# A change to a kernel

A Trainium2 kernel in raw Bass. Each change is traced through the code before it is run; then its result is given, and at the end why.

## The inputs

From the reference program:

~~~python
kernel_name = 'mk_flamingo_gated_d1_seqx_r4_ea1c3d'
~~~

The reference program's inputs, by name, type and shape:

~~~text
x: float32 [8, 256, 512]
ctx_2048: float32 [8, 256, 512]
g_xattn: float32 [1]
g_ffn: float32 [1]
L0_ffn_w1: float32 [2048, 512]
L0_ffn_b1: float32 [2048]
L0_ffn_w2: float32 [512, 2048]
L0_ffn_b2: float32 [512]
~~~

## The kernel

This version passes the check below. Parts that the changes do not touch are left out, as marked.

~~~python
from contextlib import ExitStack
import concourse.bass as bass
from concourse import mybir
F32 = mybir.dt.float32
BF16 = mybir.dt.bfloat16
F16 = mybir.dt.float16
ACT = mybir.ActivationFunctionType
ALU = mybir.AluOpType
AX = mybir.AxisListType
P = 128
B, S, D = 8, 256, 512
H, HD = 16, 32
INNER = 2048
NT = S // P
NC = D // P
NI = INNER // P
NN = INNER // 512
PAIRS = H // 2
GROUPS = H // 4
# ... lines 20 to 26 stand in the diff
BIAS = 9
CREDIT = 1
EPS_LN = 1e-5
EPS_RMS = 1e-6
EPS_Q = 1e-5
QMAX = 127.0
ROUND16 = 1536.0
class Batch:
    def __init__(self, n, half, parity):
        self.n, self.half, self.par = n, half, parity
def hold(eng, passed, sem, value):
    eng.wait_ge(sem, value)
    if not isinstance(value, int):
        eng.sem_inc(passed, 1)
class Chain:
    def __init__(self, eng, passed, sem):
        self.passed = passed
        self.eng, self.sem, self.base, self.count = eng, sem, 0, 0
# ... lines 45 to 50 left out
    def hold(self):
        hold(self.eng, self.passed, self.sem, self.base + self.count)
    def link(self, ins):
        self.mark(ins)
        self.hold()
def pipeline(eng, step, chain=None):
    step(Batch(0, 0, 0), attn=True, ffn=False, prep=True)
    rounds = (B - 2) // 2
    before = chain.count if chain else 0
    with eng.Fori(0, rounds) as i:
        if chain:
            chain.base, chain.count = chain.per_round * i + before, 0
        step(Batch(2 * i + 1, i, 1), attn=True, ffn=True, prep=True)
        step(Batch(2 * i + 2, i + 1, 0), attn=True, ffn=True, prep=True)
# ... lines 65 to 68 left out
    step(Batch(B - 1, (B - 1) // 2, 1), attn=True, ffn=True, prep=False)
    step(Batch(B, B // 2, 0), attn=False, ffn=True, prep=False)
def build(nc, x, ctxT, ctx, g_xattn, g_ffn, w1T, b1, w2T, b2, out):
    with ExitStack() as stack:
        def sb(name, shape, dt=F32):
            return stack.enter_context(nc.sbuf_tensor(name, shape, dt))
        def sem(name):
            return stack.enter_context(nc.semaphore(name))
# ... lines 77 to 79 left out
        ones_f = sb("ones_f", [P, P])
# ... lines 81 to 90 left out
        w2_sign = sb("w2_sign", [P, NI, D], F16)
        mag_part = sb("mag_part", [P, 2, 4])
        mag = sb("mag", [P, 2])
# ... lines 94 to 99 left out
        k_stack = [sb(f"k_stack{i}", [P, H, S], F16) for i in range(2)]
        q_stack = [sb(f"q_stack{i}", [P, H, S], F16) for i in range(2)]
# ... lines 102 to 112 left out
        kh = sb("kh", [P, NC, S], F16)
        kl = sb("kl", [P, NC, S], F16)
        qh = sb("qh", [P, NC, S], F16)
        ql = sb("ql", [P, NC, S], F16)
# ... lines 117 to 150 left out
        hT = [sb(f"hT{t}", [P, NI, P], F16) for t in range(NT)]
        y_out = [sb(f"y_out{t}", [P, D]) for t in range(NT)]
        ps_s = [stack.enter_context(nc.psum_tensor(f"ps_s{i}", [P, 2, 512], F32)) for i in range(2)]
        ps_q = [stack.enter_context(nc.psum_tensor(f"ps_q{i}", [P, 2, S], F32)) for i in range(2)]
        ps_f = [stack.enter_context(nc.psum_tensor(f"ps_f{i}", [P, 512], F32)) for i in range(2)]
        maxT_ps = ps_s[1][0:2 * H, 0, CAUSAL:512].bitcast(F16)
        mag_ps = ps_f[0][:, 0:2]
# ... lines 158 to 168 left out
        mag_added = sem("mag_added")
        mag_spread = sem("mag_spread")
        b1_split = sem("b1_split")
        b1_placed = sem("b1_placed")
        scales_made = sem("scales_made")
        b2_done = sem("b2_done")
        x_loaded = [sem(f"x_loaded{i}") for i in range(2)]
# ... lines 176 to 183 stand in the diff
        rstd_ready = sem("rstd_ready")
        xn_ready = sem("xn_ready")
        q_turned = sem("q_turned")
        qh_ready = sem("qh_ready")
        ql_ready = sem("ql_ready")
        k_amax_ready = sem("k_amax_ready")
        k_top_ready = sem("k_top_ready")
        k_scale_ready = sem("k_scale_ready")
        kh_ready = sem("kh_ready")
        kl_ready = sem("kl_ready")
        scores_ready = sem("scores_ready")
        scores_used = sem("scores_used")
# ... lines 196 to 198 left out
        shifted_ready = sem("shifted_ready")
# ... lines 200 to 202 left out
        oT_ready = sem("oT_ready")
# ... lines 204 to 223 left out
        y_done = sem("y_done")
        passed = {e: sem(f"passed_{e}") for e in ("sp", "pool", "dve")}
        dve_order = sem("dve_order")
        pool_order = sem("pool_order")
        block = stack.enter_context(nc.Block())
# ... lines 229 to 231 left out
        out_d = out.rearrange("b (t p) d -> b t p d", p=P)
# ... lines 233 to 235 left out
        def _(sp):
            def load(b):
                n, half, par = b.n, b.half, b.par
                if not isinstance(n, int) or n >= 2:
                    hold(sp, passed['sp'], mid_ready, GROUPS * (n - 1))
                sp.dma_start(x_in[par][:], x_d[n]).then_inc(x_loaded[par], 16)
                if not isinstance(n, int) or n >= 1:
                    hold(sp, passed['sp'], kl_ready, n)
                sp.dma_start(kT[:], kT_d[n]).then_inc(k_loaded, 16)
# ... lines 245 to 271 stand in the diff
            sp.dma_start(b1_rest[:], b1.to_broadcast((BIAS, INNER))).then_inc(small_loaded, 16)
            sp.dma_start(b2_row[:], b2.to_broadcast((P, D))).then_inc(small_loaded, 16)
# ... lines 274 to 281 stand in the diff
                sp.dma_start(b1_parts[rows], b1_part[part - 1][rows]).then_inc(b1_placed, 16)
            def load_weights(pieces):
                for piece in pieces:
                    if piece >= 2:
                        hold(sp, passed['sp'], w_signed, piece - 1)
                        hold(sp, passed['sp'], w_summed, piece - 1)
# ... lines 288 to 290 left out
                        dst = dst.rearrange("p (i n) -> p i n", i=4)
                    sp.dma_start(dst, src).then_inc(w_loaded[piece % 2], 16)
            def step(b, attn, ffn, prep):
                nxt = Batch(b.n + 1, b.half + b.par, 1 - b.par)
                if prep:
                    load(nxt)
# ... lines 297 to 310 stand in the diff
        @block.gpsimd
        def _(pool):
            order = Chain(pool, passed['pool'], pool_order)
            order.link(pool.memset(minus_half[:], -0.5))
            for m in (ident_f, ident_b, ident_h):
                order.link(pool.memset(m[:], 0.0))
# ... lines 317 to 321 left out
            order.link(pool.memset(q_stack[1][0:2 * H], 0.0))
            for first in (0, H):
                order.link(pool.affine_select(
                    out=q_stack[1][0:2 * H], in_=q_stack[1][0:2 * H], pattern=[[-1, H], [0, S]],
                    compare_op=ALU.not_equal, fill=1.0, base=-first, channel_multiplier=1))
            pool.sem_inc(pick_made, 1)
            order.link(pool.memset(minus_one[:], -1.0))
            pool.memset(ones_f[:], 1.0).then_inc(consts_made, 1)
            pool.memset(v_aug[:], 1.0).then_inc(consts_made, 1)
            order.link(pool.memset(minus_half[:], -0.5))
            def copy_v(b):
                hold(pool, passed['pool'], v_loaded, 16 * (b.n + 1))
                if isinstance(b.n, int) and b.n == 0:
                    pool.wait_ge(consts_made, 6)
                    hold(pool, passed['pool'], tanh_done, 1)
                else:
                    hold(pool, passed['pool'], pv_ready, PAIRS * b.n)
                pool.tensor_scalar(v_aug[:, :, :, 0:HD], v_in[:], tanhs[:, 0:1], 0.0,
                                   ALU.mult, ALU.add).then_inc(v_ready, 1)
            def norm1(n):
                hold(pool, passed['pool'], stats_q, n + 1)
                pool.tensor_tensor(rstd_q[:], var_q[:], minus_half[:], ALU.pow).then_inc(rstd_ready, 1)
            def reduce_k(n):
                hold(pool, passed['pool'], k_amax_ready, n + 1)
                pool.partition_all_reduce(k_top[:], k_amax[:], P,
                                          bass.bass_isa.ReduceOp.max).then_inc(k_top_ready, 1)
# ... lines 348 to 354 stand in the diff
            norm1(0)
            k_high(Batch(0, 0, 0))
            def rms_h(f, t):
                at = slice(t, t + 1)
                hold(pool, passed['pool'], ssq_done, NT * f + t + 1)
                order.link(pool.tensor_scalar(w_h[:, at], ssq[:, at], 1.0, INNER * EPS_RMS,
                                              ALU.mult, ALU.add))
                order.link(pool.tensor_tensor(gain_h[:, at], w_h[:, at], minus_half[:, 0:1], ALU.pow))
                hold(pool, passed['pool'], amax_h_ready, NT * f + t + 1)
# ... lines 364 to 372 left out
            def scale_y(n):
                hold(pool, passed['pool'], stats_y, n + 1)
                pool.tensor_tensor(gain_y[:], w_y[:], minus_half[:], ALU.pow).then_inc(gain_y_ready, 1)
                hold(pool, passed['pool'], lim_y_ready, n + 1)
                if isinstance(n, int) and n == 0:
# ... lines 378 to 388 left out
            def add_b2(f, par):
                if isinstance(f, int) and f == 0:
                    pool.wait_ge(b2_done, 1)
                hold(pool, passed['pool'], y_int_ready, NT * (f + 1))
                pool.tensor_tensor(x_mid[par][:], x_mid[par][:],
                                   b2_gated[:, None, :].to_broadcast((P, NT, D)),
                                   ALU.add).then_inc(mid_gated, 1)
            def step(b, attn, ffn, prep):
                n, f = b.n, b.n - 1
                nxt = Batch(n + 1, b.half + b.par, 1 - b.par)
                def mask_probs(p):
                    hold(pool, passed['pool'], exp_done, PAIRS * n + p + 1)
                    for j in range(2):
                        diag = pT[p % 4][:, j, :].rearrange("p (s q) -> p s q", q=P)[:, 0::2, :]
                        last = pool.affine_select(out=diag, in_=diag, pattern=[[0, 2], [1, P]],
                                                  compare_op=ALU.is_ge, fill=0.0, base=0,
                                                  channel_multiplier=-1)
                    last.then_inc(probs_ready, 1)
                def add_residual(g):
                    hold(pool, passed['pool'], att_ready, GROUPS * n + g + 1)
                    if g == 0:
                        hold(pool, passed['pool'], x_loaded[b.par], 16 * (b.half + 1))
                    cols = slice(g * P, (g + 1) * P)
                    pool.tensor_tensor(x_mid[b.par][:, :, cols], x_in[b.par][:, :, cols],
                                       att[:, :, cols], ALU.add).then_inc(mid_ready, 1)
                def round_tile(t):
                    rms_h(f, t)
# ... lines 416 to 435 stand in the diff
                    mask_probs(7)
                    add_residual(2)
                    add_residual(3)
                    scale_y(n)
            order.per_round = 2 * POOL_LINKS
            pipeline(pool, step, order)
        @block.scalar
        def _(act):
            act.wait_ge(small_loaded, 64)
            act.activation(tanhs[:], gates[:], ACT.Tanh).then_inc(tanh_done, 1)
            def q_high(b):
# ... lines 447 to 453 stand in the diff
            q_high(Batch(0, 0, 0))
            def step(b, attn, ffn, prep):
                n, f = b.n, b.n - 1
                def sign(piece):
                    act.wait_ge(w_loaded[piece % 2], 16 * (piece // 2 + 1))
                    dst = w1_sign[:, piece, :] if piece < 4 else \
                        w2_sign[:, 4 * (piece - 4):4 * (piece - 3), :].rearrange("p i n -> p (i n)")
                    act.activation(dst, h[piece % 2][:], ACT.Sign).then_inc(w_signed, 1)
                def turn_y(t):
                    act.wait_ge(y_turned, NT * f + t + 1)
                    act.activation(yT[:, :, t, :], ps_f[t][:, 0:256].bitcast(F16)
                                   .rearrange("p (c q) -> p c q", q=P), ACT.Copy,
                                   bias=-ROUND16).then_inc(yT_ready, 1)
# ... lines 467 to 475 left out
                def exp(p):
                    act.wait_ge(shifted_ready, PAIRS * n + p + 1)
                    if p >= 4:
                        act.wait_ge(pv_ready, PAIRS * n + p - 3)
                    elif not (isinstance(n, int) and n == 0):
                        act.wait_ge(pv_ready, PAIRS * (n - 1) + p + 5)
                    act.activation(pT[p % 4][:], ps_s[0][:, :, 0:CAUSAL], ACT.Exp,
                                   scale=exp_scale[b.par][:]).then_inc(exp_done, 1)
                def keep_oT(p):
                    act.wait_ge(pv_ready, PAIRS * n + p + 1)
                    if p >= 4:
                        act.wait_ge(o_ready, GROUPS * n + (p - 4) // 2 + 1)
                    elif not (isinstance(n, int) and n == 0):
                        act.wait_ge(o_ready, GROUPS * (n - 1) + p // 2 + 3)
                    act.activation(oT[p % 4][:], ps_q[p % 2][:, 0, :], ACT.Copy).then_inc(oT_ready, 1)
                def turn_h(t, half):
                    act.wait_ge(h_turned, 2 * (NT * f + t) + half + 1)
# ... lines 493 to 520 stand in the diff
                    for k in range(5, 8):
# ... lines 522 to 541 stand in the diff
                            sign(piece)
                else:
# ... lines 544 to 557 stand in the diff
                        for t in range(NT):
# ... lines 559 to 571 stand in the diff
                for j in range(2):
                    s, q, k = ps_s[1][:, j, :], q_stack[b.par][rows, 2 * p + j], \
                        k_stack[b.par][rows, 2 * p + j]
                    pe.matmul(s[:, 0:P], q[:, 0:P], k[:, 0:P], start=True, stop=False,
                              skip_group_check=True)
                    pe.matmul(s[:, P:CAUSAL], q[:, P:S], k[:, 0:S], start=False, stop=False,
# ... lines 578 to 581 left out
                last.then_inc(scores_ready, 1)
            def turn_max(b):
                pe.wait_ge(max_split, b.n + 1)
                for t in range(NT):
                    last = pe.transpose(maxT_ps[:, t * P:(t + 1) * P], max_hl[:, t, :], ident_h[:])
                last.then_inc(max_turned, 1)
            def shifted(b, p):
# ... lines 589 to 593 left out
                if p or not (isinstance(n, int) and n == 0):
                    pe.wait_ge(exp_done, PAIRS * n + p)
                for j in range(2):
                    s, q, k = ps_s[0][:, j, :], q_stack[b.par][:, 2 * p + j], \
                        k_stack[b.par][:, 2 * p + j]
                    pe.matmul(s[:, 0:S], k[:, 0:P], q[:, 0:S], start=True, stop=True)
                    last = pe.matmul(s[:, S:CAUSAL], k[:, P:S], q[:, P:S], start=True, stop=True)
                last.then_inc(shifted_ready, 1)
            def times_v(b, p, prep):
                n = b.n
# ... lines 604 to 617 stand in the diff
                                         v_aug[:, k, 2 * p + j, :], pT[p % 4][:, j, keys],
                                         start=k == 0, stop=k == 1)
                last.then_inc(pv_ready, 1)
            def turn_back(b, p):
                n, g = b.n, p // 2
                pe.wait_ge(oT_ready, PAIRS * n + p + 1)
                if p % 2 == 0:
                    if g:
                        pe.wait_ge(att_ready, GROUPS * n + g)
                    elif not (isinstance(n, int) and n == 0):
# ... lines 628 to 633 left out
            def turn_y(f, t):
                pe.wait_ge(y_int_ready, NT * f + t + 1)
                if t == 0:
                    pe.wait_ge(y_done, NT * f + CREDIT)
# ... lines 638 to 647 left out
            def up(f, k):
# ... lines 649 to 663 left out
            def turn_h(f, t, half):
                if half:
                    pe.wait_ge(hT_ready, 2 * (NT * f + t) + 1)
                else:
# ... lines 668 to 670 left out
                    else:
                        pe.wait_ge(y_done, NT * f + 1 + CREDIT)
# ... lines 673 to 676 left out
                last.then_inc(h_turned, 1)
            def down(f, t, chunks=range(NI)):
                if chunks[0] == 0:
                    pe.wait_ge(hT_ready, 2 * (NT * f + t) + 2)
                for i in chunks:
                    last = pe.matmul(ps_f[0][:, :], hT[t][:, i, :], w2_sign[:, i, :],
# ... lines 683 to 782 stand in the diff
            order = Chain(dve, passed['dve'], dve_order)
            order.per_round = 2 * DVE_LINKS
            def stats1(n, half, par):
                dve.wait_ge(x_loaded[par], 16 * (half + 1))
                if not (isinstance(n, int) and n == 0):
                    dve.wait_ge(rstd_ready, n)
                for t in range(NT):
                    order.mark(dve.bn_stats(bn_q[:, t, :], x_in[par][:, t, :]))
            def stats1_sum(n):
                order.hold()
# ... lines 793 to 796 left out
            def norm1(n, par):
                dve.wait_ge(rstd_ready, n + 1)
                if not (isinstance(n, int) and n == 0):
                    dve.wait_ge(q_turned, 2 * n)
                for t in range(NT):
                    last = dve.tensor_scalar(xn[:, t, :], x_in[par][:, t, :], mv_q[:, t, 0:1],
                                             rstd_q[:, t:t + 1], ALU.subtract, ALU.mult)
                last.then_inc(xn_ready, 1)
            def q_low(b):
# ... lines 806 to 812 stand in the diff
            def k_largest(n):
                dve.wait_ge(k_loaded, 16 * (n + 1))
                if not (isinstance(n, int) and n == 0):
                    dve.wait_ge(k_top_ready, n)
                dve.tensor_reduce(k_amax[:], kT[:], AX.XY, ALU.max,
                                  apply_absolute_value=True).then_inc(k_amax_ready, 1)
            def k_exponent(n):
                dve.wait_ge(k_top_ready, n + 1)
                if not (isinstance(n, int) and n == 0):
                    dve.wait_ge(kh_ready, n)
# ... lines 823 to 828 left out
                order.mark(dve.reciprocal(k_scale[:], k_pow2[:]))
                order.mark(dve.tensor_scalar(exp_scale[par][:], k_pow2[:], SCALE / K_TOP, None, ALU.mult))
                order.wait()
                dve.tensor_scalar(k_scale[:], k_scale[:], K_TOP, None,
                                  ALU.mult).then_inc(k_scale_ready, 1)
# ... lines 834 to 845 stand in the diff
                    last = dve.tensor_reduce(neg_max[:, t, 2 * p:2 * p + 2], s[:, :, cols], AX.X,
                                             ALU.max, negate=True)
                last.then_inc(scores_used, 1)
            def split_max(n):
                dve.wait_ge(scores_used, PAIRS * (n + 1))
                if not (isinstance(n, int) and n == 0):
                    dve.wait_ge(max_turned, n)
                order.mark(dve.tensor_copy(max_hl[:, :, 0:H], neg_max[:]))
                order.wait()
                dve.tensor_tensor(max_hl[:, :, H:2 * H], neg_max[:], max_hl[:, :, 0:H],
                                  ALU.subtract).then_inc(max_split, 1)
            def spread_max(n, par):
                dve.wait_ge(max_turned, n + 1)
                order.mark(dve.tensor_copy(maxT[PARTS * HD:P, :], maxT_ps))
                order.wait()
                for heads in (slice(0, 4), slice(4, H)):
                    dve.tensor_copy(q_stack[par][PARTS * HD:P, heads, :],
                                    maxT[PARTS * HD:P, None, :].to_broadcast((
                                        2 * H, heads.stop - heads.start, S))).then_inc(max_ready, 1)
            def scale_att(n, g):
                dve.wait_ge(o_ready, GROUPS * n + g + 1)
                order.mark(dve.reciprocal(inv_sum[:], o_group[:, :, :, HD]))
                order.wait()
                if not (isinstance(n, int) and n == 0):
                    dve.wait_ge(mid_ready, GROUPS * (n - 1) + g + 1)
                dve.tensor_tensor(
                    att[:, :, g * P:(g + 1) * P].rearrange("p t (h e) -> p t h e", e=HD),
                    o_group[:, :, :, 0:HD], inv_sum[:, :, :, None].to_broadcast((P, NT, 4, HD)),
                    ALU.mult).then_inc(att_ready, 1)
            def y_sums(n, par):
                dve.wait_ge(mid_ready, GROUPS * (n + 1))
                for t in range(NT):
                    order.mark(dve.bn_stats(bn_y[:, t, :], x_mid[par][:, t, :]))
            def y_stats():
                order.hold()
                for t in range(NT):
                    order.mark(dve.bn_aggr(mv_y[:, t, :], bn_y[:, t, :]))
            def y_centre(par):
                order.wait()
                dve.tensor_scalar(w_y[:], mv_y[:, :, 1], D * (1 + EPS_RMS), D * EPS_RMS * EPS_LN,
                                  ALU.mult, ALU.add).then_inc(stats_y, 1)
                for t in range(NT):
                    order.mark(dve.tensor_scalar(xc[:, t, :], x_mid[par][:, t, :], mv_y[:, t, 0:1],
                                                 None, ALU.subtract))
                order.wait()
                order.mark(dve.tensor_reduce(amax_y[:], xc[:], AX.X, ALU.max,
                                             apply_absolute_value=True))
            def y_limit(n):
                dve.wait_ge(gain_y_ready, n + 1)
                order.wait()
                order.mark(dve.tensor_tensor(lim_y[:], amax_y[:], gain_y[:], ALU.mult))
                order.wait()
                order.mark(dve.tensor_scalar(lim_y[:], lim_y[:], EPS_Q, None, ALU.max))
                order.wait()
                order.mark(dve.reciprocal(inv_y[:], lim_y[:]))
                order.hold()
                dve.sem_inc(lim_y_ready, 1)
            def y_round(n):
# ... lines 904 to 908 left out
                if not (isinstance(n, int) and n == 0):
# ... lines 910 to 913 left out
            def largest_h(f, t):
                dve.wait_ge(gelu_done, NN * (NT * f + t + 1))
                dve.tensor_reduce(amax_h[:, t:t + 1], h[t][:], AX.X, ALU.max,
                                  apply_absolute_value=True).then_inc(amax_h_ready, 1)
            def finish(f, par, t):
                dve.wait_ge(down_ready, NT * f + t + 1)
                dve.wait_ge(mid_gated, f + 1)
                dve.wait_ge(out_stored[t], 16 * (f + CREDIT))
                dve.scalar_tensor_tensor(out=y_out[t][:], in0=ps_f[0][:, :], scalar=dq_h[:, t:t + 1],
                                         in1=x_mid[par][:, t, :], op0=ALU.mult,
                                         op1=ALU.add).then_inc(y_done, 1)
# ... lines 925 to 930 left out
            def add_weights():
                dve.wait_ge(w_summed, 8)
                dve.tensor_reduce(mag[:], mag_part[:], AX.X, ALU.add).then_inc(mag_added, 1)
                dve.tensor_scalar(b2_gated[:], b2_row[:], tanhs[:, 1:2], None,
                                  ALU.mult).then_inc(b2_done, 1)
            def weight_scales():
                dve.wait_ge(mag_spread, 1)
                order.mark(dve.tensor_scalar(w_scale[:], mag_ps, 1.0 / (INNER * D), 1.0 / QMAX,
# ... lines 939 to 953 left out
            dve.sem_inc(y_done, CREDIT)
            k_largest(0)
            stats1(0, 0, 0)
            stats1_sum(0)
            norm1(0, 0)
            k_exponent(0)
            k_scales(0)
            q_low(Batch(0, 0, 0))
# ... lines 962 to 971 stand in the diff
                nxt = Batch(n + 1, b.half + b.par, other)
# ... lines 973 to 1029 stand in the diff
def kernel(x, ctx_2048, g_xattn, g_ffn, L0_ffn_w1, L0_ffn_b1, L0_ffn_w2, L0_ffn_b2):
    import numpy as np
    import concourse.bacc as bacc
    from concourse.bass_utils import run_bass_kernel_spmd
    arrays = {
        "x": x,
# ... lines 1036 to 1052 left out
~~~

## The check

Each version is built for the chip and then run in the instruction-level simulator with its race detector on. The run must end, and the outputs must be finite and agree with the reference within bounds. A version can fail by a data race, a semaphore race, a deadlock, NaN or inf, wrong values, a read of memory that it has not written, or a refusal by the build. The simulator fills memory that was never written with NaN and refuses most reads of bytes that still belong to an earlier tile.

## Change 1, to the kernel above

~~~diff
--- before.py
+++ after.py
@@ -20,7 +20,9 @@
 CAUSAL = P + S
 SCALE = float(HD) ** -0.5
 PARTS = 3
-STACKED = 16 * 4 * PARTS
+STACKED = 16 * 2 * PARTS
+ORDER = (0, 2, 4, 6, 1, 3, 5, 7)
+EARLY = 4
 K_TOP = 16.0
 TINY = 1e-30
 MASKED = -1.0e30
@@ -176,8 +178,8 @@
         k_loaded = sem("k_loaded")
         v_loaded = sem("v_loaded")
         pick_placed = sem("pick_placed")
-        k_stacked = [sem(f"k_stacked{i}") for i in range(2)]
-        q_stacked = [sem(f"q_stacked{i}") for i in range(2)]
+        k_stacked = [[sem(f"k_stacked{i}{j}") for j in range(2)] for i in range(2)]
+        q_stacked = [[sem(f"q_stacked{i}{j}") for j in range(2)] for i in range(2)]
         out_stored = [sem(f"out_stored{t}") for t in range(NT)]
         v_ready = sem("v_ready")
         stats_q = sem("stats_q")
@@ -245,27 +247,30 @@
                 if not isinstance(n, int) or n >= 1:
                     hold(sp, passed['sp'], v_ready, n)
                 sp.dma_start(v_in[:], v_d[n]).then_inc(v_loaded, 16)
-            def stack_parts(parts, stacked, done):
+            def stack_half(parts, stacked, half, done):
                 for group, part in enumerate(parts):
-                    for j in range(4):
+                    for j in (2 * half, 2 * half + 1):
                         sp.dma_start(stacked[HD * group:HD * group + HD, j::4, :],
                                      part[HD * j:HD * j + HD, :, :]).then_inc(done, 16)
-            def stack_q(b):
-                hold(sp, passed['sp'], qh_ready, 2 * (b.n + 1))
-                hold(sp, passed['sp'], ql_ready, 2 * (b.n + 1))
-                if not isinstance(b.n, int) or b.n >= 2:
-                    hold(sp, passed['sp'], shifted_ready, PAIRS * (b.n - 1))
-                if isinstance(b.n, int) and b.n == 1:
-                    sp.wait_ge(pick_placed, 32)
-                stack_parts((qh, qh, ql), q_stack[b.par], q_stacked[b.par])
-            def stack_k(b):
-                hold(sp, passed['sp'], kh_ready, b.n + 1)
-                hold(sp, passed['sp'], kl_ready, b.n + 1)
-                if not isinstance(b.n, int) or b.n >= 2:
-                    hold(sp, passed['sp'], shifted_ready, PAIRS * (b.n - 1))
-                stack_parts((kh, kl, kh), k_stack[b.par], k_stacked[b.par])
-            for t in range(NT):
-                sp.sem_inc(out_stored[t], 16 * CREDIT)
+            def stack_q(b, half):
+                if half == 0:
+                    hold(sp, passed['sp'], ql_ready, 2 * (b.n + 1))
+                    hold(sp, passed['sp'], qh_ready, 2 * (b.n + 1))
+                    if isinstance(b.n, int) and b.n == 1:
+                        sp.wait_ge(pick_placed, 32)
+                stack_half((qh, qh, ql), q_stack[b.par], half, q_stacked[b.par][half])
+            def stack_k(b, half):
+                if half == 0:
+                    hold(sp, passed['sp'], kh_ready, b.n + 1)
+                    hold(sp, passed['sp'], kl_ready, b.n + 1)
+                    if not isinstance(b.n, int) or b.n >= 2:
+                        hold(sp, passed['sp'], shifted_ready, PAIRS * (b.n - 1))
+                stack_half((kh, kl, kh), k_stack[b.par], half, k_stacked[b.par][half])
+            def stack(b):
+                stack_k(b, 0)
+                stack_q(b, 0)
+                stack_k(b, 1)
+                stack_q(b, 1)
             load(Batch(0, 0, 0))
             sp.dma_start(gates[:, 0:1], g_xattn.to_broadcast((P, 1))).then_inc(small_loaded, 16)
             sp.dma_start(gates[:, 1:2], g_ffn.to_broadcast((P, 1))).then_inc(small_loaded, 16)
@@ -274,8 +279,7 @@
             sp.wait_ge(pick_made, 1)
             for i in range(2):
                 sp.dma_start(k_stack[i][PARTS * HD:P], q_stack[1][0:2 * H]).then_inc(pick_placed, 16)
-            stack_k(Batch(0, 0, 0))
-            stack_q(Batch(0, 0, 0))
+            stack(Batch(0, 0, 0))
             sp.wait_ge(b1_split, 1)
             for part in range(1, 3):
                 rows = slice(3 * part, 3 * part + 3)
@@ -297,14 +301,9 @@
                 if not ffn:
                     load_weights(range(4))
                 if prep:
-                    stack_k(nxt)
-                    stack_q(nxt)
+                    stack(nxt)
                 if not ffn:
                     load_weights(range(4, 8))
-                if ffn:
-                    for t in range(NT):
-                        hold(sp, passed['sp'], y_done, NT * (b.n - 1) + t + 1 + CREDIT)
-                        sp.dma_start(out_d[b.n - 1, t], y_out[t][:]).then_inc(out_stored[t], 16)
             pipeline(sp, step)
             for t in range(NT):
                 sp.wait_ge(out_stored[t], 16 * (B + CREDIT))
@@ -348,7 +347,8 @@
             def k_high(b):
                 hold(pool, passed['pool'], k_scale_ready, b.n + 1)
                 if not (isinstance(b.n, int) and b.n == 0):
-                    hold(pool, passed['pool'], k_stacked[1 - b.par], STACKED * (b.half + b.par))
+                    for stacked in k_stacked[1 - b.par]:
+                        hold(pool, passed['pool'], stacked, STACKED * (b.half + b.par))
                 pool.tensor_scalar(kh[:], kT[:], k_scale[:], 0.0, ALU.mult,
                                    ALU.add).then_inc(kh_ready, 1)
             reduce_k(0)
@@ -416,20 +416,25 @@
                     round_h(f, t)
                 if attn:
                     copy_v(b)
-                    for p in range(4):
-                        mask_probs(p)
-                if ffn:
-                    add_b2(f, 1 - b.par)
                 if prep:
                     reduce_k(n + 1)
                     norm1(n + 1)
+                if ffn:
+                    add_b2(f, 1 - b.par)
+                if prep:
                     k_high(nxt)
                 if ffn:
                     round_tile(0)
+                if attn:
+                    mask_probs(0)
+                    mask_probs(1)
+                if ffn:
                     round_tile(1)
                 if attn:
+                    mask_probs(2)
+                    mask_probs(3)
+                    add_residual(0)
                     mask_probs(4)
-                    add_residual(0)
                     mask_probs(5)
                     add_residual(1)
                     mask_probs(6)
@@ -447,7 +452,8 @@
                 for half in range(2):
                     act.wait_ge(q_turned, 2 * b.n + half + 1)
                     if half == 0 and not (isinstance(b.n, int) and b.n == 0):
-                        act.wait_ge(q_stacked[1 - b.par], STACKED * (b.half + b.par))
+                        for stacked in q_stacked[1 - b.par]:
+                            act.wait_ge(stacked, STACKED * (b.half + b.par))
                     act.activation(qh[:, 2 * half:2 * half + 2, :],
                                    ps_q[half][:],
                                    ACT.Copy).then_inc(qh_ready, 1)
@@ -493,28 +499,21 @@
                     act.activation(hT[t][:, 8 * half:8 * half + 8, :],
                                    ps_f[0][:, :].bitcast(F16).rearrange("p (i q) -> p i q", q=P),
                                    ACT.Copy, bias=-ROUND16).then_inc(hT_ready, 1)
-                if attn:
-                    exp(0)
-                    exp(1)
-                    keep_oT(0)
-                    exp(2)
-                    keep_oT(1)
-                    exp(3)
-                    keep_oT(2)
+                def store():
+                    for t in range(NT):
+                        act.wait_ge(y_done, NT * f + t + 1 + CREDIT)
+                        act.dma_start(out_d[f, t], y_out[t][:]).then_inc(out_stored[t], 16)
                 if ffn:
                     for t in range(NT):
                         turn_y(t)
                     act.activation(dq_partsT[:], dq_ps, ACT.Copy).then_inc(bias_ready, 1)
-                if not ffn:
-                    sign(0)
-                    sign(1)
-                if attn:
-                    keep_oT(3)
-                if ffn:
                     for k in range(4):
                         gelu(k)
                     square(0)
                     gelu(4)
+                else:
+                    sign(0)
+                    sign(1)
                 if prep:
                     q_high(Batch(n + 1, b.half + b.par, 1 - b.par))
                 if ffn:
@@ -522,20 +521,28 @@
                         gelu(k)
                     square(1)
                 if attn:
-                    exp(4)
+                    exp(0)
+                    exp(1)
                     if ffn:
                         turn_h(0, 0)
                         turn_h(0, 1)
-                    exp(5)
-                    keep_oT(4)
-                    exp(6)
-                    keep_oT(5)
+                    exp(2)
+                    keep_oT(0)
+                    exp(3)
+                    keep_oT(1)
+                    exp(4)
+                    keep_oT(2)
                     if ffn:
                         turn_h(1, 0)
-                    exp(7)
-                    keep_oT(6)
+                    exp(5)
+                    keep_oT(3)
                     if ffn:
                         turn_h(1, 1)
+                    exp(6)
+                    keep_oT(4)
+                    exp(7)
+                    keep_oT(5)
+                    keep_oT(6)
                     keep_oT(7)
                     if not ffn:
                         for piece in range(2, 8):
@@ -544,14 +551,16 @@
                     for t in range(NT):
                         for half in range(2):
                             turn_h(t, half)
+                if ffn:
+                    store()
             pipeline(act, step)
         @block.tensor
         def _(pe):
             pe.wait_ge(consts_made, 6)
             def turn_q(b):
                 pe.wait_ge(xn_ready, b.n + 1)
-                if not (isinstance(b.n, int) and b.n == 0):
-                    pe.wait_ge(oT_ready, PAIRS * (b.n - 1) + 4)
+                if not (isinstance(b.n, int) and b.n <= 1):
+                    pe.wait_ge(oT_ready, PAIRS * (b.n - 1))
                 for half in range(2):
                     for k in range(2):
                         c = 2 * half + k
@@ -559,13 +568,13 @@
                             last = pe.transpose(ps_q[half][:, k, t * P:(t + 1) * P],
                                                 xn[:, t, c * P:(c + 1) * P], ident_f[:])
                     last.then_inc(q_turned, 1)
-            def scores(b, p):
-                n = b.n
-                if p == 0:
-                    pe.wait_ge(k_stacked[b.par], STACKED * (b.half + 1))
-                    pe.wait_ge(q_stacked[b.par], STACKED * (b.half + 1))
-                if p:
-                    pe.wait_ge(scores_used, PAIRS * n + p)
+            def scores(b, i):
+                n, p = b.n, ORDER[i]
+                if i in (0, PAIRS // 2):
+                    pe.wait_ge(k_stacked[b.par][p % 2], STACKED * (b.half + 1))
+                    pe.wait_ge(q_stacked[b.par][p % 2], STACKED * (b.half + 1))
+                if i:
+                    pe.wait_ge(scores_used, PAIRS * n + i)
                 elif not (isinstance(n, int) and n == 0):
                     pe.wait_ge(max_ready, 2 * n - 1)
                 rows = slice(0, PARTS * HD)
@@ -604,14 +613,12 @@
                 pe.wait_ge(probs_ready, PAIRS * n + p + 1)
                 if p == 0:
                     pe.wait_ge(v_ready, n + 1)
-                if p in (4, 5) and prep:
-                    pe.wait_ge(ql_ready, 2 * (n + 1) + p - 3)
-                    pe.wait_ge(qh_ready, 2 * (n + 1) + p - 3)
+                if p < 2 and (prep or (isinstance(n, int) and n == 0)):
+                    m = n + 1 if prep else n
+                    pe.wait_ge(ql_ready, 2 * m + p + 1)
+                    pe.wait_ge(qh_ready, 2 * m + p + 1)
                 elif p >= 2 or not (isinstance(n, int) and n == 0):
                     pe.wait_ge(oT_ready, PAIRS * n + p - 1)
-                else:
-                    pe.wait_ge(ql_ready, p + 1)
-                    pe.wait_ge(qh_ready, p + 1)
                 for k, keys, queries in ((0, slice(0, S), slice(0, S)), (1, slice(S, CAUSAL), slice(P, S))):
                     for j in range(2):
                         last = pe.matmul(ps_q[p % 2][2 * HD * j:2 * HD * (j + 1), 0, queries],
@@ -683,100 +690,104 @@
                                      start=i == 0, stop=i == NI - 1)
                 if chunks[-1] == NI - 1:
                     last.then_inc(down_ready, 1)
+            def total_mag():
+                pe.wait_ge(mag_added, 1)
+                pe.matmul(mag_ps, ones_f[:], mag[:], start=True, stop=True).then_inc(mag_spread, 1)
             def step(b, attn, ffn, prep):
                 n, f = b.n, b.n - 1
                 nxt = Batch(n + 1, b.half + b.par, 1 - b.par)
                 if attn:
+                    scores(b, 4)
+                if ffn:
+                    for t in range(NT):
+                        turn_y(f, t)
+                if attn:
+                    scores(b, 5)
+                if ffn:
+                    up(f, 0)
+                if attn:
+                    scores(b, 6)
+                if ffn:
+                    up(f, 1)
+                    up(f, 2)
+                if attn:
+                    scores(b, 7)
+                if ffn:
+                    up(f, 3)
+                if prep:
+                    turn_q(nxt)
+                if ffn:
+                    up(f, 4)
+                    up(f, 5)
+                if attn:
+                    turn_max(b)
+                if ffn:
+                    up(f, 6)
+                if attn:
                     shifted(b, 0)
+                if ffn:
+                    up(f, 7)
+                if attn:
                     shifted(b, 1)
+                    if ffn:
+                        turn_h(f, 0, 0)
                     times_v(b, 0, prep)
+                    if ffn:
+                        turn_h(f, 0, 1)
                     shifted(b, 2)
                     times_v(b, 1, prep)
+                    turn_back(b, 0)
                     shifted(b, 3)
+                    if ffn:
+                        down(f, 0, range(8))
                     times_v(b, 2, prep)
+                    turn_back(b, 1)
                     shifted(b, 4)
-                if ffn:
-                    for t in range(NT):
-                        turn_y(f, t)
-                    up(f, 0)
-                if attn:
+                    if ffn:
+                        down(f, 0, range(8, NI))
                     times_v(b, 3, prep)
-                if ffn:
-                    for k in range(1, 5):
-                        up(f, k)
-                if prep:
-                    turn_q(nxt)
-                if ffn:
-                    for k in range(5, 8):
-                        up(f, k)
-                if attn:
-                    turn_back(b, 0)
-                    turn_back(b, 1)
+                    turn_back(b, 2)
+                    shifted(b, 5)
                     if ffn:
-                        turn_h(f, 0, 0)
+                        turn_h(f, 1, 0)
                     times_v(b, 4, prep)
+                    turn_back(b, 3)
+                    shifted(b, 6)
                     if ffn:
-                        turn_h(f, 0, 1)
-                    shifted(b, 5)
+                        turn_h(f, 1, 1)
+                    times_v(b, 5, prep)
+                    turn_back(b, 4)
+                    shifted(b, 7)
                     if prep:
                         scores(nxt, 0)
-                    turn_back(b, 2)
-                    turn_back(b, 3)
+                    times_v(b, 6, prep)
+                    turn_back(b, 5)
                     if prep:
                         scores(nxt, 1)
-                    times_v(b, 5, prep)
-                    shifted(b, 6)
+                    times_v(b, 7, prep)
+                    turn_back(b, 6)
                     if ffn:
-                        down(f, 0, range(8))
+                        down(f, 1, range(3))
+                    turn_back(b, 7)
+                    if ffn:
+                        down(f, 1, range(3, NI))
+                    if not ffn:
+                        total_mag()
                     if prep:
                         scores(nxt, 2)
-                    if ffn:
-                        down(f, 0, range(8, NI))
-                    turn_back(b, 4)
-                    times_v(b, 6, prep)
-                    shifted(b, 7)
-                    if prep:
                         scores(nxt, 3)
-                    turn_back(b, 5)
-                    if ffn:
-                        turn_h(f, 1, 0)
-                    times_v(b, 7, prep)
-                    if ffn:
-                        turn_h(f, 1, 1)
-                    turn_back(b, 6)
-                    if prep:
-                        scores(nxt, 4)
-                    turn_back(b, 7)
-                    if prep:
-                        scores(nxt, 5)
-                    if ffn:
-                        down(f, 1, range(5))
-                    if prep:
-                        scores(nxt, 6)
-                    if ffn:
-                        down(f, 1, range(5, 10))
-                    if prep:
-                        scores(nxt, 7)
-                    if ffn:
-                        down(f, 1, range(10, NI))
-                    if prep:
-                        turn_max(nxt)
                 else:
                     for t in range(NT):
                         for half in range(2):
                             turn_h(f, t, half)
                         down(f, t)
                 if not ffn:
-                    pe.wait_ge(mag_added, 1)
-                    pe.matmul(mag_ps, ones_f[:], mag[:], start=True,
-                              stop=True).then_inc(mag_spread, 1)
                     pe.wait_ge(scales_made, 1)
                     pe.wait_ge(w_signed, 8)
                     pe.wait_ge(b1_placed, 32)
             turn_q(Batch(0, 0, 0))
-            for p in range(PAIRS):
-                scores(Batch(0, 0, 0), p)
-            turn_max(Batch(0, 0, 0))
+            for i in range(EARLY):
+                scores(Batch(0, 0, 0), i)
             pipeline(pe, step)
         @block.vector
         def _(dve):
@@ -806,7 +817,8 @@
                 for half in range(2):
                     dve.wait_ge(qh_ready, 2 * b.n + half + 1)
                     if half == 0 and not (isinstance(b.n, int) and b.n == 0):
-                        dve.wait_ge(q_stacked[1 - b.par], STACKED * (b.half + b.par))
+                        for stacked in q_stacked[1 - b.par]:
+                            dve.wait_ge(stacked, STACKED * (b.half + b.par))
                     two = slice(2 * half, 2 * half + 2)
                     dve.tensor_tensor(ql[:, two, :], ps_q[half][:],
                                       qh[:, two, :], ALU.subtract).then_inc(ql_ready, 1)
@@ -834,12 +846,14 @@
             def k_low(b):
                 dve.wait_ge(kh_ready, b.n + 1)
                 if not (isinstance(b.n, int) and b.n == 0):
-                    dve.wait_ge(k_stacked[1 - b.par], STACKED * (b.half + b.par))
+                    for stacked in k_stacked[1 - b.par]:
+                        dve.wait_ge(stacked, STACKED * (b.half + b.par))
                 dve.scalar_tensor_tensor(out=kl[:], in0=kT[:], scalar=k_scale[:], in1=kh[:],
                                          op0=ALU.mult, op1=ALU.subtract).then_inc(kl_ready, 1)
-            def row_max(n, p):
-                dve.wait_ge(scores_ready, PAIRS * n + p + 1)
-                if p == 0 and not (isinstance(n, int) and n == 0):
+            def row_max(n, i):
+                p = ORDER[i]
+                dve.wait_ge(scores_ready, PAIRS * n + i + 1)
+                if i == 0 and not (isinstance(n, int) and n == 0):
                     dve.wait_ge(max_split, n)
                 s = ps_s[1]
                 for t, cols in ((0, slice(0, P)), (1, slice(P, CAUSAL))):
@@ -962,10 +976,8 @@
             k_low(Batch(0, 0, 0))
             dve.wait_ge(tanh_done, 1)
             split_b1()
-            for p in range(PAIRS):
-                row_max(0, p)
-            split_max(0)
-            spread_max(0, 0)
+            for i in range(EARLY):
+                row_max(0, i)
             def step(b, attn, ffn, prep):
                 n, f = b.n, b.n - 1
                 other = 1 - b.par
@@ -973,57 +985,58 @@
                 if prep:
                     k_largest(n + 1)
                     stats1(n + 1, nxt.half, other)
+                if attn:
+                    row_max(n, 4)
+                if prep:
                     stats1_sum(n + 1)
                     k_exponent(n + 1)
+                if attn:
+                    row_max(n, 5)
+                if prep:
                     norm1(n + 1, other)
                     k_scales(other)
-                if not ffn:
+                if attn:
+                    row_max(n, 6)
+                    row_max(n, 7)
+                    split_max(n)
+                if prep:
+                    k_low(nxt)
+                if ffn:
+                    largest_h(f, 0)
+                if prep:
+                    q_low(nxt)
+                if attn:
+                    spread_max(n, b.par)
+                if ffn:
+                    largest_h(f, 1)
+                else:
                     weights((0, 1))
-                if ffn:
-                    largest_h(f, 0)
-                if prep:
-                    k_low(nxt)
-                    q_low(nxt)
-                if ffn:
-                    largest_h(f, 1)
                 if attn:
                     scale_att(n, 0)
+                if ffn:
+                    finish(f, other, 0)
+                if attn:
+                    scale_att(n, 1)
+                    scale_att(n, 2)
                     if prep:
                         row_max(n + 1, 0)
-                    scale_att(n, 1)
+                    scale_att(n, 3)
                     if prep:
                         row_max(n + 1, 1)
-                        row_max(n + 1, 2)
-                if ffn:
-                    finish(f, other, 0)
-                if attn:
-                    if prep:
-                        row_max(n + 1, 3)
-                    scale_att(n, 2)
-                    if prep:
-                        row_max(n + 1, 4)
-                    scale_att(n, 3)
-                    if prep:
-                        row_max(n + 1, 5)
-                    y_sums(n, b.par)
-                    if prep:
-                        row_max(n + 1, 6)
-                    y_stats()
-                    y_centre(b.par)
-                    if prep:
-                        row_max(n + 1, 7)
-                        split_max(n + 1)
-                    y_limit(n)
                     if not ffn:
-                        spread_max(n + 1, other)
                         weights(range(2, 8))
                         add_weights()
                         weight_scales()
+                    y_sums(n, b.par)
+                    y_stats()
+                    y_centre(b.par)
+                    y_limit(n)
                     y_round(n)
                 if ffn:
                     finish(f, other, 1)
-                if prep and ffn:
-                    spread_max(n + 1, other)
+                if prep:
+                    row_max(n + 1, 2)
+                    row_max(n + 1, 3)
             pipeline(dve, step, order)
 DVE_LINKS = 25
 POOL_LINKS = 18
~~~

### Trace

1. The hunks, in order:
   - Constants: `STACKED` falls from 16\*4\*3=192 to 16\*2\*3=96; `ORDER` and `EARLY` are new.
   - Semaphores: `k_stacked` and `q_stacked` become 2x2 lists, by parity and half.
   - SP: `stack_parts` becomes `stack_half`. `stack_q` loses its `shifted_ready` hold. The loop `sp.sem_inc(out_stored[t], 16 * CREDIT)` is removed. The output stores leave SP.
   - Pool: `k_high` waits on both halves; `mask_probs`, `add_b2` and `round_tile` are reordered.
   - ACT: `q_high` waits on both halves; exp/keep_oT are reordered; `store()` is new, an `act.dma_start` from `y_out`.
   - PE: `turn_q`, `scores` and `times_v` waits change, `total_mag` is factored out, and the step is reordered. It touches `ps_s`, `ps_q` and `ps_f`.
   - DVE: both-half waits in `q_low` and `k_low`; `row_max` is indexed through `ORDER`; the step is reordered.

2. Does the half split match what `scores` reads? Half 0 stores j=0,1, that is heads 0,1 mod 4, which are pairs p=0,2,4,6. Half 1 holds p=1,3,5,7. `ORDER` runs the even pairs at i=0..3 and the odd ones at i=4..7, and `if i in (0, PAIRS // 2)` waits on `[p % 2]`, with p=0 and then p=1. Each half has 3 groups x 2 j x 16 = 96 per batch, equal to `STACKED`. The wait `STACKED * (b.half + 1)` gives 96 for n=0, 192 for n=2 and 384 for n=6. The counts agree.

3. Does `stack_q` overwrite `q_stack` while `shifted(n-2)` reads it? Its hold is gone, but `stack` calls `stack_k(b, 0)` first, on the same queue, and that holds `shifted_ready` at `PAIRS * (b.n - 1)` before any q DMA is issued. For b.n=2 the value is 8, all of batch 0. The line in `stack_k` closes it.

4. Does `turn_q(1)` overwrite `ps_q` before batch 0 has been read, since its wait is skipped for `b.n <= 1`? PE has already passed `scores(Batch(0,0,0), 0)`, which waits on `q_stacked[0][0]` 96. SP issued those DMAs only after holding `ql_ready` 2 and `qh_ready` 2. Both reads of `ps_q` are therefore finished. For b.n=4 the wait is `oT_ready` 24, every `keep_oT` of batches 0 to 2, which fits `turn_q(4)` standing before the `times_v` calls of batch 3.

5. Does `times_v` overwrite `ps_q` too early? With prep, p=0 waits `ql_ready` and `qh_ready` 2(n+1)+1, half 0 of the next batch in `ps_q[0]`; p=1 waits for 2(n+1)+2. At n=7, without prep, p=0 waits `oT_ready` 55, which is p=6 of batch 6, the last user of `ps_q[0]`. At p=2, 8n+1 is p=0. All fit.

6. Bank of `maxT_ps`: it shares `ps_s[1]` with the scores. `turn_max(b)` waits `max_split` n+1, after all eight `row_max` calls, and `scores(nxt, 0)` waits `max_ready` 2(n+1)-1 = 2n+1, met only after the copy out of `maxT_ps` has been waited on. Closed.

7. Can the new order lock up in step 0? DVE reaches `spread_max(0)` after `q_low(nxt)`, which needs ACT's `q_high`, which needs `turn_q(nxt)`; PE issues that before `turn_max`. `weights((0, 1))` follows, releasing SP's pieces 2 and 3, then `stack(1)`, then `scores(nxt, 0)`. `scores(nxt, 1)` needs `row_max(1, 0)`, which stands after `scale_att(0, 2)`; that needs `turn_back` 4 and 5, both earlier on PE. `total_mag` waits `mag_added`; DVE reaches `add_weights` after `scale_att(0, 3)` and `row_max(1, 1)`, and their producers, `turn_back(b, 7)` and `scores(nxt, 1)`, precede `total_mag`. ACT's signs 2 to 7 follow `keep_oT(7)`. No cycle shows in step 0.

8. What went with the removed SP lines? The old preamble ran `sp.sem_inc(out_stored[t], 16 * CREDIT)` for t=0 and 1, with `CREDIT = 1`, so each `out_stored[t]` started at 16. The consumer is unchanged: `dve.wait_ge(out_stored[t], 16 * (f + CREDIT))` in `finish`. Is the credit granted elsewhere now? The added lines contain one increment of this semaphore, `.then_inc(out_stored[t], 16)` in ACT's `store()`. The ACT preamble has only the `small_loaded` wait, the tanh and `q_high`. DVE's preamble grants `y_done`, through `dve.sem_inc(y_done, CREDIT)`, but not `out_stored`. No printed line restores it.

9. Values at the first trip with ffn, step n=1, f=0. DVE comes to `finish(0, other, 0)` and waits `out_stored[0] >= 16`; the value is 0. The only increment is from `store()` at f=0, which first does `act.wait_ge(y_done, NT * f + t + 1 + CREDIT)`, that is y_done >= 2 for t=0. `y_done` is 1 from its credit, and its second increment is `.then_inc(y_done, 1)` on the very instruction in `finish` that stands behind the wait. DVE waits for ACT's store, and the store waits for DVE's finish.

10. Could another path break the circle? `y_done` has no other printed producer. ACT may stop even before `store`: after the stalled `finish`, DVE never reaches `scale_att(1, 1)`, so PE's `turn_back` for g=2 waits on `att_ready` 4+2=6 and stalls too. SP's closing `sp.wait_ge(out_stored[t], 16 * (B + CREDIT))` asks for 144, while eight stores could give only 128. So even the final count is 16 short.

11. The remaining move of the stores to the ACT queue: the Trainium skill page on DMA states that a DMA from ACT is a hardware-generated one, and `store` waits `y_done` before reading `y_out`. The move itself is legal; what is missing is the credit.

12. Weighing: the stacking, `ps_q` and score orders close by the lines in steps 2 to 6. The lost credit acts on every schedule, at the first `finish` and again in the final count. Some left-out lines could hide a race met earlier, but none shows. The forecast is a run that stops with DVE waiting on `out_stored[0]` in step 1.

Verdict before the run: it deadlocks (chance of passing: 3 in 100).

### Result

The version deadlocked.

~~~text
DeadlockException: Deadlock detected!
simulate(): machine quiescent with 23 timeline(s) still parked — deadlock:
  core 0 I-1163: parked on SemWait { wait: SyncWait { sync_type: semaphore, id: 168, ant_name: Some("h_turned"), wait_mode: sem_ge_reg, wait_value: None, wait_reg: Some("Activation_tmp_1160") }, receive_overhead_ns: 8 }
  core 0 I-2064: parked on SemWait { wait: SyncWait { sync_type: semaphore, id: 171, ant_name: Some("y_done"), wait_mode: sem_ge_reg, wait_value: None, wait_reg: Some("PE_tmp_1804") }, receive_overhead_ns: 29 }
  core 0 I-216: parked on SemWait { wait: SyncWait { sync_type: semaphore, id: 153, ant_name: Some("mid_ready"), wait_mode: sem_ge_reg, wait_value: None, wait_reg: Some("SP_tmp_213") }, receive_overhead_ns: 0 }
[cut]
~~~

## Trying a fix

Steps 8 and 9 found it: the `out_stored` credit is gone. The message fits `y_done` stuck at 1: PE asks 2 in `turn_h(0, 1, 0)`, ACT then lacks `h_turned`, and SP lacks `mid_ready`. The cut text shows no DVE line.

~~~diff
--- before.py
+++ after.py
@@ -272,4 +272,6 @@
                 stack_k(b, 1)
                 stack_q(b, 1)
+            for t in range(NT):
+                sp.sem_inc(out_stored[t], 16 * CREDIT)
             load(Batch(0, 0, 0))
             sp.dma_start(gates[:, 0:1], g_xattn.to_broadcast((P, 1))).then_inc(small_loaded, 16)
~~~

Each `out_stored[t]` starts at 16, so `finish(0, other, t)` passes its wait and releases `store()`. Eight stores then reach the closing 144. Every store increment follows the `finish` wait through `y_done`, so no early count should be uncertain. SP no longer pauses for stores, and later rounds were never reached, so a hidden race or cycle in the new order remains the main risk. The printed waits show none. Chance of passing: 86 in 100.

The patched version passed the check.

The run confirms that the credit cures the fault; it was not made on a chip. The two lines add no wait and give up nothing: the stores stay on ACT's queue, and the restacking and new orders stay. The hunks were run only together, so none is proven alone. That PE was in `turn_h(0, 1, 0)` is likely, not certain: the branches before its `y_done` wait are left out.

## Why change 1 failed

The rule comes from the code: a wait needs enough increments that do not themselves depend on it. Before the change, SP's preamble granted 16 to each `out_stored[t]` unconditionally, so the first `finish` on each output tile could pass before any store had run. The Trainium skill's page on debugging hangs lists unsatisfiable semaphore waits as a cause, so a chip would hang too (not run).

The trace in hindsight. Steps 8 and 9 decided it, and they hold.

Step 10 is false in "PE's `turn_back` for g=2 waits on `att_ready` 4+2=6 and stalls too". The sum is right, but PE issues `turn_h(f, 1, 0)` before `turn_back(b, 4)`. Its printed wait asks for `y_done` 2, so PE likely stops there first, on the semaphore the message names. Step 10's remark that ACT may stop before `store` is confirmed by its parking on `h_turned`.

The counts 144 and 128 hold. The patched version's pass shows, in the simulator, that no left-out line hides another failure in the restacking and reordering of steps 2 to 7.

To carry over. When a change moves or deletes code that signals a semaphore, check that every initial credit on which a remaining wait relies is still issued. Compare the first wait's value with the increments that can come before it.
